# A change to a kernel

A Trainium2 kernel in raw Bass. Each change is traced through the code before it is run; then its result is given, and at the end why.

## The inputs

From the reference program:

~~~python
kernel_name = 'mk_decoder_preln_d2_seqx_r8_7fb845'
~~~

The reference program's inputs, by name, type and shape:

~~~text
x: float32 [64, 64, 256]
ctx_2048: float32 [64, 64, 256]
L0_attn_mu_r: float32 [256]
L0_attn_mu_k: float32 [256]
L0_attn_mu_v: float32 [256]
L0_attn_wkv_w: float32 [256]
L0_attn_wkv_u: float32 [256]
L0_attn_Wr: float32 [256, 256]
L0_attn_Wk: float32 [256, 256]
L0_attn_Wv: float32 [256, 256]
L0_attn_Wo: float32 [256, 256]
L0_xattn_w_in: float32 [192, 64]
L0_xattn_b_in: float32 [192]
L0_xattn_w_out: float32 [64, 64]
L0_xattn_b_out: float32 [64]
L0_xattn_w_ct: float32 [64, 64]
L0_xattn_b_ct: float32 [64]
L0_ffn_w_gate_up: float32 [2048, 256]
L0_ffn_w_proj: float32 [256, 1024]
L1_attn_Wq: float32 [256, 256]
L1_attn_bq: float32 [256]
L1_attn_Wk: float32 [256, 256]
L1_attn_bk: float32 [256]
L1_attn_Wv: float32 [256, 256]
L1_attn_bv: float32 [256]
L1_attn_Wo: float32 [256, 256]
L1_attn_bo: float32 [256]
L1_ffn_Wr: float32 [256, 8]
L1_ffn_Wg: float32 [8, 256, 256]
L1_ffn_Wu: float32 [8, 256, 256]
L1_ffn_Wd: float32 [8, 256, 256]
~~~

## The kernel

This version passes the check below. Parts that the changes do not touch are left out, as marked.

~~~python
from contextlib import ExitStack
import numpy as np
import concourse.bass as bass
from concourse import mybir
F32 = mybir.dt.float32
BF16 = mybir.dt.bfloat16
ALU = mybir.AluOpType
ACT = mybir.ActivationFunctionType
AX = mybir.AxisListType
P = 128
SEQS, T, D = 64, 64, 256
PAIRS = SEQS * T // P
NT = D // P
S2 = P // T
HW = 8
HD = T // HW
NH = 16
DH = D // NH
BAND = 64
WIN = P + BAND
# ... lines 21 to 23 left out
PARTS_R = 2
# ... lines 25 to 31 left out
C_BAND = C_H16 + 8
C_CAUSAL = C_BAND + 2 * WIN
# ... lines 34 to 43 left out
C_TOKEN = C_SPARE + BLOCKS
C_SELECT = C_TOKEN + 2 * (PAIRS // PARTS_R)
C_ALL = C_SELECT + 4 * P
def constant_table():
# ... lines 48 to 52 left out
    for mt in range(NT):
        i = mt * P + row[:, None]
        j = mt * BAND + np.arange(WIN)[None, :]
        c[:, C_BAND + mt * WIN:C_BAND + (mt + 1) * WIN] = np.where(abs(i - j) <= BAND, 0.0, -BIG)
# ... lines 57 to 64 left out
    for to in range(P):
        head, d = divmod(to, 8)
        g, b, a = head // 4, head // 2 % 2, head % 2
        c[32 * g + 16 * a + d, C_SELECT + b * P + to] = 1.0
        c[32 * g + 16 * a + 8 + d, C_SELECT + (2 + b) * P + to] = 1.0
# ... lines 70 to 78 left out
def nth(run, per, k):
    return run * per + k
def wait(eng, sem, value):
    if isinstance(value, int) and value <= 0:
        return
    eng.wait_ge(sem, value)
# ... lines 85 to 100 left out
        self.ps = ctx.enter_context(nc.psum_tensor("ps", [P, 8, 512], F32))
# ... lines 102 to 114 left out
def normalise(nc, v, core, out, p, width=1):
    last = None
    for w in range(width):
        last = nc.vector.tensor_scalar(out[:, w, :] if width > 1 else out,
# ... lines 119 to 123 left out
        self.core = core
# ... lines 125 to 139 left out
def load_x(core, x_dram, const_dram, first, others, zeros, tiles):
    nc = core.nc
    parts, each = 4, PAIRS // 4
    with ExitStack() as ctx:
# ... lines 144 to 154 left out
        with nc.Block() as block:
            @block.sync
            def _(sp):
                sp.dma_start(core.c[:], const_dram).then_inc(consts, 16)
                for to, of in first:
                    sp.dma_start(to, of).then_inc(weights[0], 16)
# ... lines 161 to 170 left out
            def _(a):
# ... lines 172 to 174 left out
                for i in range(1, len(tiles), 2):
                    a.wait_ge(turned, i + 1)
                    to, of = copy_tile(i)
                    nc.scalar.activation(to, of, ACT.Copy).then_inc(copied[1], 1)
# ... lines 179 to 193 left out
            def _(g):
                g.wait_ge(cleared, len(zeros))
                for to, of in others:
                    g.dma_start(to, of).then_inc(weights[1], 16)
# ... lines 198 to 204 left out
def wide_attention(core, name, ctx_dram, w=None, later=None):
    nc, c, ps = core.nc, core.c, core.ps
    banded = w is not None
    NHS = S2 * HW
    width = WIN if banded else D
    RING = 2
    LEAD = 3
# ... lines 212 to 219 stand in the diff
    PARTS = 3
    R_MAX = ROWS * HD
    R_ALL = R_MAX + PARTS
    MX = HW * NT
    LATER_FROM = 2
    later_loads, later_landed = later if later else ((), None)
    with ExitStack() as ctx:
# ... lines 227 to 238 left out
        qp = [[sb(f"qp{u}{s}", [P, HW, D], BF16) for s in range(S2)] for u in range(2)]
        kp = [[sb(f"kp{u}{s}", [P, HW, D], BF16) for s in range(S2)] for u in range(2)]
        mx = [sb(f"mx{s}", [P, MX]) for s in range(S2)]
# ... lines 242 to 244 left out
        ident16 = sb("ident16", [P, P], BF16)
# ... lines 246 to 248 left out
        o_sb = sb("o", [P, 2, D])
        rden = sb("rden", [P, D])
        on = sb("on", [P, D])
        if banded:
            band16 = sb("band16", [P, NT, WIN], BF16)
            masked = sb("masked", [P, NT, WIN], BF16)
# ... lines 255 to 264 left out
        scores, maxed, max_parts, max_turned, max_kept = (sem(n) for n in ("scores", "maxed", "max_parts", "max_turned", "max_kept"))
        scores_t, exped, multiplied, o_kept, aligned, normal = (sem(n) for n in ("scores_t", "exped", "multiplied", "o_kept", "aligned", "normal"))
        gated_mm, gated, out_mm = (sem(n) for n in ("gated_mm", "gated", "out_mm"))
        def idx(p, j):
            return nth(p, NHS, j)
        def run(p, s):
# ... lines 271 to 276 stand in the diff
            @block.sync
            def _(sp):
                def load_context(p, u):
                    if banded:
                        wait(sp, gated, 2 * (p - 1))
                        to = enc[u][:]
# ... lines 283 to 286 left out
                def store(p, u):
# ... lines 288 to 291 left out
                    at = 0
                    for part, n in Q_ROWS:
                        src = parts[:, 0, part, :].rearrange("p (a d) -> p a d", a=1).broadcast_to([P, n, D])
                        sp.dma_start(scratch[u][0, :, at:at + n, :], src).then_inc(stored[u], 16)
                        at += n
                    at = 0
                    for n in K_ROWS:
                        sp.dma_start(scratch[u][1, :, at:at + n, :], parts[:, 1, 0:n, :]).then_inc(stored[u], 16)
                        at += n
                def place(p, u, s):
                    if s == 0:
                        sp.wait_ge(stored[u], by_parity(p, u, 96))
                    wait(sp, scores_t, idx(p - 2, HW * (s + 1)))
                    for m, to in enumerate((qp, kp)):
# ... lines 306 to 308 left out
                def place_maxima(p, u, s):
                    sp.wait_ge(max_kept, run(p, s) + 1)
                    rows = qp[u][s][R_MAX:R_MAX + PARTS, :, :].rearrange("r h (m n) -> r (h m) n", n=P)
# ... lines 312 to 334 left out
                    load_context(2, 0)
                place_maxima(0, 0, 0)
                over(sp, PAIRS, step)
            @block.tensor
            def _(pe):
                def make_scores(p, u, j):
# ... lines 341 to 351 stand in the diff
                    if h == 0:
                        pe.wait_ge(rows_in[u][s], by_parity(p, u, 16))
                    wait(pe, exped, idx(p, j) - RING + 1)
                    for nt in range(NT):
                        lo = nt * BAND if banded else 0
                        out = ps[:, BANK_T + j % RING, nt * D:nt * D + width]
                        mm = nc.tensor.matmul(out, kp[u][s][0:R_ALL, h, nt * P:(nt + 1) * P], qp[u][s][0:R_ALL, h, lo:lo + width],
                                              start=True, stop=not banded)
                        if banded:
                            mm = nc.tensor.matmul(out, ident16[:], band16[:, nt, :], start=False, stop=True)
                    mm.then_inc(scores_t, 1)
                def multiply(p, u, part):
                    t, nt = divmod(part, NT)
                    if nt == 0:
                        pe.wait_ge(exped, idx(p, QUAD * (t + 1)))
                    if part == 0:
                        pe.wait_ge(vo_ready, p + 1)
                        wait(pe, o_kept, p)
                    first = t % 2 == 0 and nt == 0
                    q = slice(0, D) if first or not banded else slice(nt * BAND, nt * BAND + WIN)
                    for g in range(QUAD):
                        out = ps[g * COLS:(g + 1) * COLS, BANK_O, t // 2 * D + q.start:t // 2 * D + q.stop]
# ... lines 374 to 388 stand in the diff
                    wait(pe, max_kept, run(p - 2, 0) + 1)
                    nc.tensor.matmul(ps[:, BANK_PREP, 0:D], w["q"], xn[u][:], start=True, stop=True)
                    nc.tensor.matmul(ps[:, BANK_PREP, D:2 * D], w["k"], xn[u][:], start=True, stop=True).then_inc(projected, 1)
                def make_values(p, u):
                    wait(pe, max_kept, run(p, 0))
                    if banded:
                        if p == 0:
                            pe.wait_ge(qk_ready, 2)
                        for nt in range(NT):
                            mm = nc.tensor.matmul(ps[:, BANK_PREP, nt * P:(nt + 1) * P], xn[u][:, nt * P:(nt + 1) * P], w["v"],
                                                  start=True, stop=True)
                    else:
                        pe.wait_ge(landed[u], by_parity(p, u))
                        wait(pe, vo_ready, p)
                        for nt in range(NT):
                            mm = nc.tensor.transpose(ps[:, BANK_PREP, nt * P:(nt + 1) * P], qk[u][:, 1, nt * P:(nt + 1) * P], core.ident)
                    mm.then_inc(v_made, 1)
                def turn_maxima(p, s):
# ... lines 407 to 412 left out
                    nc.tensor.transpose(ps[:, BANK_PREP, 0:P // 2].bitcast(BF16), mparts[:], ident16[:]).then_inc(max_turned, 1)
                def gate_product(p):
                    pe.wait_ge(normal, nth(p, 3, 3))
                    wait(pe, fin.made, nth(p - 1, 3, 1))
                    nc.tensor.matmul(ps[:, BANK_END, 0:D], w["out"], on[:], start=True, stop=True).then_inc(gated_mm, 1)
                def out_product(p):
                    pe.wait_ge(gated, nth(p, 2, 2))
                    nc.tensor.matmul(ps[:, BANK_END, 0:D], w["ct"], y[:], start=True, stop=True).then_inc(out_mm, 1)
                def step(p, u, first, last):
                    for j in range(NHS):
                        ahead = next_head(p, u, j + RING)
                        if there(ahead[0]):
                            make_scores_t(*ahead)
                        ahead = next_head(p + 1, 1 - u, j + LEAD)
                        if there(ahead[0]):
                            make_scores(*ahead)
                        if j % 2 == 1 and j > 1:
# ... lines 430 to 437 stand in the diff
                            make_values(p + 1, 1 - u)
                        if not last and j == 8:
# ... lines 440 to 446 stand in the diff
                if banded:
                    project(0, 0)
                    project(1, 1)
                make_values(0, 0)
                pe.wait_ge(preset, 1)
# ... lines 452 to 456 left out
                    project(2, 0)
                for j in range(LEAD):
                    make_scores(1, 1, j)
                pe.wait_ge(k_preset, 16 * 2 * S2)
                for j in range(RING):
# ... lines 462 to 468 stand in the diff
            @block.vector
            def _(v):
                def maxima(p, j):
# ... lines 472 to 489 stand in the diff
                        wait(v, v_made, p - 1)
                        normalise(nc, v, core, xn[u][:], p).then_inc(normed, 1)
                    else:
# ... lines 493 to 499 stand in the diff
                def normal_o(p):
                    v.wait_ge(normal, nth(p, 3, 2))
                    if banded:
                        wait(v, gated_mm, p)
                    else:
                        wait(v, fin.made, nth(p - 1, 3, 1))
                    nc.vector.tensor_tensor(on[:], ps[:, BANK_N, 0:D], rden[:], ALU.mult).then_inc(normal, 1)
                def gate_by_context(p, u):
                    v.wait_ge(gated_mm, p + 1)
                    nc.vector.tensor_scalar(gate[:], ps[:, BANK_END, 0:D], w["b_out"], 0.0, ALU.add, ALU.max).then_inc(gated, 1)
# ... lines 510 to 512 left out
                def new_x(p, u):
                    if banded:
                        v.wait_ge(out_mm, p + 1)
                        nc.vector.scalar_tensor_tensor(out=core.x[:, p, :], in0=ps[:, BANK_END, 0:D], scalar=w["b_ct"],
                                                       in1=core.x[:, p, :], op0=ALU.add, op1=ALU.add).then_inc(fin.made, 1)
                    else:
                        v.wait_ge(normal, nth(p, 3, 3))
                        nc.vector.tensor_tensor(core.x[:, p, :], on[:], core.x[:, p, :], ALU.add).then_inc(fin.made, 1)
                    fin.statistics(nc, v, p)
                def values(p, u):
                    v.wait_ge(v_made, p + 1)
                    wait(v, multiplied, TURNS * (p - 1))
                    for nt in range(NT):
                        src = ps[:, BANK_PREP, nt * P:(nt + 1) * P].rearrange("p (g a d) -> p g a d", a=2, d=HD)
# ... lines 527 to 529 left out
                        if banded:
                            ins = nc.vector.tensor_tensor(out, src, w["b_v"].rearrange("p (g a d) -> p g a d", a=2, d=HD), ALU.add)
                        else:
                            ins = nc.vector.tensor_copy(out, src)
                    ins.then_inc(vo_ready, 1)
                def step(p, u, first, last):
                    for j in range(NHS):
                        ahead = next_head(p + 1, 1 - u, j + LEAD)
                        if there(ahead[0]):
                            maxima(ahead[0], ahead[2])
                        if j == 4 and not last:
# ... lines 541 to 551 stand in the diff
                        if j == 14 and not first and banded:
                            new_x(p - 1, 1 - u)
                normalise_q(0, 0)
                normalise_q(1, 1)
                nc.vector.memset(mparts[:], 0.0)
                ins = nc.vector.tensor_copy(ident16[:], core.ident)
                if banded:
                    ins = nc.vector.tensor_copy(band16[:].rearrange("p a b -> p (a b)"), c[:, C_BAND:C_BAND + NT * WIN])
                ins.then_inc(preset, 1)
                for u in range(2):
                    ins = nc.vector.memset(vs[u][:].rearrange("p a b c -> p (a b c)"), 0.0)
                ins.then_inc(preset, 1)
                v.wait_ge(preset, 2)
                for u in range(2):
                    for nt in range(NT):
                        base = vs[u][:, 0, nt, HD:2 * HD]
                        head = NT * COLS
                        ins = nc.vector.memset(bass.AP(base.tensor, base.offset, [list(base.ap[0]), [2 * head, NHS // 2], [head + 2 * HD, 2], [1, HD]]), 1.0)
                if banded:
                    for r in range(2 * QUAD):
                        for nt in range(NT):
                            lo = WIN if nt == 0 else 0
                            ins = nc.vector.memset(pr[r][:, nt, lo:lo + D - WIN], 0.0)
                ins.then_inc(preset, 1)
# ... lines 576 to 583 left out
                for half in range(2):
                    reciprocal_sums(PAIRS - 1, half)
# ... lines 586 to 590 left out
            def _(a):
                def exponentials(p, j):
                    a.wait_ge(scores_t, idx(p, j) + 1)
                    wait(a, multiplied, TURNS * p + 2 * (j // QUAD) - 2)
                    src = ps[:, BANK_T + j % RING, :].rearrange("p (a m) -> p a m", a=NT)[:, :, 0:width]
                    base = pr[j % (2 * QUAD)][:, 0, 0:width]
                    out = bass.AP(base.tensor, base.offset, [list(base.ap[0]), [D + (BAND if banded else 0), NT], [1, width]])
# ... lines 598 to 604 stand in the diff
                    wait(a, left_over, 2 * (p - 1))
                    nc.scalar.activation(qk[u][:, 0, :], ps[:, BANK_PREP, 0:D], ACT.Identity, bias=w["b_q"])
                    nc.scalar.activation(qk[u][:, 1, :], ps[:, BANK_PREP, D:2 * D], ACT.Identity, bias=w["b_k"]).then_inc(qk_ready, 1)
                def round_1(p, u):
                    if banded:
# ... lines 610 to 618 left out
                    nc.scalar.activation(parts[:, :, 1, :], rest[:], ACT.Copy).then_inc(rounded, 1)
                def keep_maxima(p, u, s):
                    a.wait_ge(max_turned, run(p, s) + 1)
                    if not (isinstance(p, int) and p < 1):
                        a.wait_ge(rows_in[1 - u][s], by_parity(p - 1, 1 - u, 16))
# ... lines 624 to 636 stand in the diff
                            if banded and j == 10:
                                projections(p + 3, 1 - u)
                            if j == (11 if banded else 7):
                                round_1(p + 3, 1 - u)
                            if j == (13 if banded else 9):
# ... lines 642 to 653 left out
                for j in range(RING):
                    exponentials(0, j)
                over(a, PAIRS, step)
                keep_o(PAIRS - 1)
            @block.gpsimd
            def _(g):
# ... lines 660 to 664 left out
                def split_maxima(p, s):
# ... lines 666 to 668 left out
                    g.wait_ge(maxed, idx(p, HW * (s + 1)))
                    nc.gpsimd.tensor_tensor(mparts[:, 0:MX], mx[s][:], one, ALU.mult).then_inc(max_parts, 1)
                    did(1)
                    nc.gpsimd.tensor_tensor(mrest[:], mx[s][:], mparts[:, 0:MX], ALU.subtract).then_inc(max_parts, 1)
# ... lines 673 to 676 left out
                def step(p, u, first, last):
# ... lines 678 to 685 left out
                    if 0 <= p - LATER_FROM < len(later_loads):
                        to, of = later_loads[p - LATER_FROM]
                        g.dma_start(to, of).then_inc(later_landed, 16)
                nc.gpsimd.memset(minus_one[:].rearrange("p h d -> p (h d)"), -1.0).then_inc(minus_made, 1)
                g.wait_ge(minus_made, 1)
                for u in range(2):
                    for s in range(S2):
                        g.dma_start(kp[u][s][R_MAX:R_MAX + PARTS, :, :], minus_one[:]).then_inc(k_preset, 16)
# ... lines 694 to 702 left out
def wide_weights(core, w, w_in, b_in, w_out, b_out, w_ct, b_ct, stage):
    loads, zeros, tiles = [], [], []
    def twice(n, of):
        nat = core.sb(f"wide_{n}_rows", [P, P], ctx=stage)
        zeros.append(nat[:])
        for s in range(S2):
            loads.append((nat[s * T:(s + 1) * T, s * T:(s + 1) * T], of))
# ... lines 710 to 716 left out
    col = lambda v, lo: v[lo:lo + T].rearrange("(p a) -> p a", a=1)
    for n, of, lo in (("b_q", b_in, 0), ("b_k", b_in, T), ("b_out", b_out, 0), ("b_ct", b_ct, 0)):
        for s in range(S2):
            loads.append((w[n][s * T:(s + 1) * T, :], col(of, lo)))
# ... lines 721 to 732 left out
def gated_mlp(core, name, chunks, gate_w, up_w, down_w, router=None, out_dram=None, landed=None):
    nc, c, ps = core.nc, core.c, core.ps
    moe = router is not None
    C = chunks
    BANK_G, BANK_D, BANK_X, BANK_L = 0, 2, 4, 5
    TURN, EVAC, ROUTE = (2, 3, 4) if moe else (0, 0, 2)
    with ExitStack() as ctx:
# ... lines 740 to 771 left out
        def idx(p, j):
            return nth(p, C, j)
        with nc.Block() as block:
            @block.tensor
            def _(pe):
# ... lines 777 to 782 left out
                def gate_up(p, u, j):
# ... lines 784 to 788 left out
                    wait(pe, hidden, 2 * (idx(p, j) - 1))
# ... lines 790 to 796 left out
                def down(p, u, j):
                    pe.wait_ge(hidden, 2 * (idx(p, j) + 1))
                    if moe:
                        wait(pe, added, idx(p, j) - 1)
                        bank, start, stop = BANK_D + j % 2, True, True
                    else:
                        if j == 0:
                            wait(pe, fin.made, nth(p - 2, 3, 1))
                        bank, start, stop = BANK_D + u, j == 0, j == C - 1
                    for ft in range(2):
                        mm = nc.tensor.matmul(ps[:, bank, 0:D], h[j % 2][:, ft * P:(ft + 1) * P], down_w(j, ft),
# ... lines 808 to 844 left out
            def _(a):
# ... lines 846 to 855 left out
                def tanh(p, j):
                    a.wait_ge(gu_made, idx(p, j) + 1)
# ... lines 858 to 881 left out
            def _(v):
                def make_hidden(p, j):
                    v.wait_ge(tanhed, idx(p, j) + 1)
                    nc.vector.scalar_tensor_tensor(out=tg[j % 2][:], in0=th[j % 2][:], scalar=1.0, in1=ps[:, BANK_G + j % 2, 0:D],
                                                   op0=ALU.add, op1=ALU.mult).then_inc(hidden, 1)
                    v.wait_ge(hidden, 2 * idx(p, j) + 1)
                    if not moe:
                        wait(v, downed, idx(p, j) - 1)
# ... lines 890 to 899 left out
                def add_expert(p, u, j):
                    v.wait_ge(downed, idx(p, j) + 1)
# ... lines 902 to 905 left out
                    else:
                        v.wait_ge(added, idx(p, j))
# ... lines 908 to 910 left out
                def route_max(p):
                    v.wait_ge(logits, p + 1)
                    nc.vector.tensor_reduce(lmax[:], ps[:, BANK_L, 0:E8], AX.X, ALU.max, negate=True).then_inc(routed, 1)
                def route(p, u):
                    v.wait_ge(route_exp, p + 1)
                    steps = [
# ... lines 917 to 922 left out
                        lambda: nc.vector.tensor_reduce(rank[:], ahead[:], AX.X, ALU.add),
                        lambda: nc.vector.scalar_tensor_tensor(out=chosen[:], in0=rank[:], scalar=1.5, in1=prob[:], op0=ALU.is_lt, op1=ALU.mult),
                        lambda: nc.vector.tensor_reduce(csum[:], chosen[:], AX.X, ALU.add),
# ... lines 926 to 938 left out
                def new_x(p, u):
                    v.wait_ge(inv_made, p + 1)
                    v.wait_ge(downed, idx(p, C))
# ... lines 942 to 984 left out
            if moe:
                @block.sync
                def _(sp):
                    def step(p, u, first, last):
                        sp.wait_ge(added, idx(p, C))
# ... lines 990 to 993 left out
            else:
                @block.gpsimd
                def _(g):
                    def step(p, u, first, last):
                        for j in range(C):
# ... lines 999 to 1001 left out
                            g.wait_ge(hidden, 2 * (idx(p, j) + 1))
# ... lines 1003 to 1028 left out
def ternary_weights(core, ctx, nat, landed):
    nc, ps = core.nc, core.ps
# ... lines 1031 to 1035 left out
    with ExitStack() as stage:
        sb = lambda n, shape, dt=F32: core.sb(f"tern_{n}", shape, dt, ctx=stage)
        half = sb("half", [P, sets, wide], BF16)
# ... lines 1039 to 1048 left out
        for r in range(gu_rows):
            for kt in range(NT):
                at = r * D + kt * P
                tiles.append((gu_t[:, kt, r * P:(r + 1) * P], at // wide, at % wide))
# ... lines 1053 to 1058 left out
        with nc.Block() as block:
            @block.vector
            def _(v):
                nc.vector.tensor_copy(ident[:], core.ident).then_inc(id_made, 1)
                for i in range(sets):
                    done = lambda k: v.wait_ge(steps, nth(i, PER, k))
                    v.wait_ge(halved, i + 1)
                    nc.vector.tensor_reduce(total[:], groups(half[:, i, :]), AX.X, ALU.add, apply_absolute_value=True).then_inc(steps, 1)
# ... lines 1067 to 1072 left out
                    nc.vector.tensor_tensor(groups(up[:]), groups(half[:, i, :]), spread(thr[:]), ALU.is_gt)
                    nc.vector.tensor_tensor(groups(dn[:]), groups(half[:, i, :]), spread(nthr[:]), ALU.is_lt).then_inc(steps, 1)
# ... lines 1075 to 1080 left out
            def _(g):
                for i in range(sets):
                    g.wait_ge(steps, nth(i, PER, PER))
                    wait(g, added, 2 * i)
                    nc.gpsimd.tensor_tensor(diff[:], wh[i % 2][:], half[:, i, :], ALU.subtract).then_inc(added, 1)
                    g.wait_ge(added, 2 * i + 1)
                    nc.gpsimd.tensor_tensor(quant[:, i, :], half[:, i, :], diff[:], ALU.add).then_inc(added, 1)
            @block.tensor
            def _(pe):
                pe.wait_ge(id_made, 1)
                for n, (_, i, at) in enumerate(tiles):
                    pe.wait_ge(added, 2 * (i + 1))
                    wait(pe, copied, n - 7)
                    nc.tensor.transpose(ps[:, n % 8, 0:P // 2].bitcast(BF16), quant[:, i, at:at + P], ident[:]).then_inc(turned, 1)
            @block.scalar
            def _(a):
                a.wait_ge(*landed)
                for i in range(sets):
                    nc.scalar.activation(half[:, i, :], nat[:, i, :], ACT.Copy).then_inc(halved, 1)
# ... lines 1100 to 1103 left out
def load_experts(core, ctx, wr, wg, wu, wd):
# ... lines 1105 to 1108 left out
    for t in range(NT):
        for m, of in enumerate((wg, wu)):
            loads.append((gu[:, t, :, m * D:(m + 1) * D], of[:, t * P:(t + 1) * P, :].rearrange("e k f -> k e f")))
        loads.append((down[:, t, :, :], wd[:, t * P:(t + 1) * P, :].rearrange("e k f -> k e f")))
    return (router, gu, down), loads
ROWS = BLOCKS * P
# ... lines 1115 to 1119 left out
        self.core = core
# ... lines 1121 to 1138 left out
def routed_experts(core, name, experts, regions, out_dram, landed, free):
    nc, c, ps = core.nc, core.c, core.ps
    router, gu, down = experts
    x_in, y_out = regions.x_in, regions.y_out
    PP = PAIRS // PARTS_R
# ... lines 1144 to 1147 left out
    BANK_G, BANK_X, BANK_H, BANK_D, BANK_L, BANK_P = 0, 2, 4, 5, 6, 7
# ... lines 1149 to 1163 left out
    EACH = PP // QUARTERS
    SUMMED = {BLOCKS + 14 + i: i for i in range(PP)}
    with ExitStack() as ctx:
# ... lines 1167 to 1174 left out
        first, second = (sb(n, [P, GROUPS, G, E8]) for n in ("first", "second"))
        sel = sb("sel", [P, GROUPS, G, E8], BF16)
        before, ones = (sb(n, [P, P], BF16) for n in ("before", "ones"))
# ... lines 1178 to 1182 left out
        at = [sb(f"at{k}", [P, PAIRS], I32) for k in range(2)]
# ... lines 1184 to 1208 left out
        def of(n):
# ... lines 1210 to 1228 left out
        with nc.Block() as block:
            @block.sync
            def _(sp):
                def load_block(n):
                    part, b = of(n)
# ... lines 1234 to 1245 left out
                def store_out(part, q):
                    at = part * PP + q * EACH
                    sp.wait_ge(summed, 2 * (at + EACH))
                    sp.dma_start(out_dram.rearrange("(n s) t d -> (s t) n d", s=S2)[:, at:at + EACH, :], core.x[:, at:at + EACH, :]).then_inc(left, 16)
# ... lines 1250 to 1260 left out
            def _(pe):
# ... lines 1262 to 1330 left out
                def expert_of(n):
                    part, b = of(n)
# ... lines 1333 to 1411 left out
            def _(v):
                tt = nc.vector.tensor_tensor
                wide = lambda t: t[:].rearrange("p (i a) -> p i a", a=1).broadcast_to([P, G, E8])
                rows = lambda bank: ps[:, bank, 0:G * E8].rearrange("p (i e) -> p i e", e=E8)
# ... lines 1416 to 1418 left out
                def less_maximum(g):
                    did = lambda k: v.wait_ge(routed, ROUTED * g + k)
                    v.wait_ge(logits, G * (g + 1))
                    nc.vector.tensor_reduce(lmax[:], rows(BANK_L), AX.X, ALU.max).then_inc(routed, 1)
                    did(1)
                    tt(z[:], rows(BANK_L), wide(lmax), ALU.subtract).then_inc(routed, 1)
                def ranks(g):
                    did = lambda k: v.wait_ge(routed, ROUTED * g + k)
                    v.wait_ge(route_exp, g + 1)
                    nc.vector.tensor_reduce(lsum[:], ex[:], AX.X, ALU.add).then_inc(routed, 1)
# ... lines 1429 to 1443 left out
                    nc.vector.tensor_reduce(rank[:], beats[:], AX.X, ALU.add).then_inc(routed, 1)
# ... lines 1445 to 1449 left out
                def choices(g):
# ... lines 1451 to 1453 left out
                    nc.vector.tensor_reduce(csum[:], chosen[:], AX.X, ALU.add).then_inc(routed, 1)
# ... lines 1455 to 1463 left out
                    nc.vector.tensor_reduce(row[0][:, mine, D + 1], t1[:], AX.X, ALU.add).then_inc(routed, 1)
                    did(19)
                    nc.vector.tensor_reduce(row[1][:, mine, D + 1], t2[:], AX.X, ALU.add).then_inc(routed, 1)
# ... lines 1467 to 1472 left out
                    nc.vector.tensor_reduce(at_f[0][:, mine], t1[:], AX.X, ALU.add).then_inc(routed, 1)
                    did(23)
                    nc.vector.tensor_reduce(at_f[1][:, mine], t2[:], AX.X, ALU.add).then_inc(routed, 1)
                def block_table(part):
# ... lines 1477 to 1486 left out
                    nc.vector.tensor_reduce(n_blocks[:], over_start[:], AX.X, ALU.add).then_inc(tabled, 1)
# ... lines 1488 to 1490 left out
                    nc.vector.tensor_reduce(ends[:], upto[:], AX.X, ALU.add).then_inc(tabled, 1)
# ... lines 1492 to 1495 left out
                    nc.vector.tensor_reduce(expert_f[:], past[:], AX.X, ALU.add).then_inc(tabled, 1)
# ... lines 1497 to 1506 left out
                    nc.vector.tensor_reduce(start[0][:], s1[:], AX.X, ALU.add).then_inc(tabled, 1)
                    did(12)
                    nc.vector.tensor_reduce(start[1][:], s2[:], AX.X, ALU.add).then_inc(tabled, 1)
# ... lines 1510 to 1514 left out
                    nc.vector.tensor_copy(at[0][:, mine], start[0][:]).then_inc(tabled, 1)
                    did(16)
                    nc.vector.tensor_copy(at[1][:, mine], start[1][:]).then_inc(tabled, 1)
# ... lines 1518 to 1571 left out
            def _(g):
                def scatter(p):
                    g.wait_ge(copied, p + 1)
                    for k in range(2):
                        g.indirect_dma_start(x_in[p // PP], bass.IndirectOffsetOnAxis(ap=at[k][:, p:p + 1], axis=0), row[k][:, p, :], None,
# ... lines 1577 to 1593 left out
def time_mixing(core, name, weights, mu, decay, bonus):
    nc, ps = core.nc, core.ps
    wr, wk, wv, wo = weights
    UNITS = PAIRS // 2
    Q = 2 * S2
    R = NT * Q
    L = T + 1
    NEG = -1e38
    BANK_X, BANK_R, BANK_K, BANK_V, BANK_O = 0, 1, 2, 3, 4
# ... lines 1603 to 1607 left out
    with ExitStack() as ctx:
# ... lines 1609 to 1615 left out
        kp = [sb(f"kp{u}", [P, R, L]) for u in range(2)]
# ... lines 1617 to 1627 left out
        projected, kept, maxima, diffs, exps, sums, share = (
            sem(n) for n in ("projected", "kept", "maxima", "diffs", "exps", "sums", "share"))
        out_mm, made, rstd = sem("out_mm"), sem("made"), sem("rstd")
        now = lambda t: t[:, :, 1:L]
        before = lambda t: t[:, :, 0:T]
# ... lines 1633 to 1636 left out
        with nc.Block() as block:
            @block.tensor
            def _(pe):
# ... lines 1640 to 1647 left out
                def project(q, u):
                    pe.wait_ge(x_ready, q + 1)
                    wait(pe, kept, nth(q, KEPT, 0))
                    for m, (w, bank) in enumerate(((wr, BANK_R), (wk, BANK_K), (wv, BANK_V))):
                        for ht in range(NT):
                            of = slice(ht * P, (ht + 1) * P)
# ... lines 1654 to 1660 left out
                def output(q, u):
                    pe.wait_ge(sums, nth(q, SUMS, 8))
# ... lines 1663 to 1680 left out
            def _(a):
# ... lines 1682 to 1685 left out
                def keep_products(q, u):
                    a.wait_ge(projected, q + 1)
                    wait(a, diffs, nth(q - 2, DIFFS, 4))
                    nc.scalar.activation(now(kp[u]), rows(BANK_K), ACT.Copy).then_inc(kept, 1)
                    wait(a, share, nth(q - 2, SHARE, 1))
                    nc.scalar.activation(vk[u][:], rows(BANK_V), ACT.Copy).then_inc(kept, 1)
                    wait(a, sums, nth(q - 2, SUMS, 6))
                    nc.scalar.activation(er[u][:], rows(BANK_R), ACT.Exp, scale=-1.0).then_inc(kept, 1)
                def exponentials(q):
                    a.wait_ge(diffs, nth(q, DIFFS, 1))
                    wait(a, sums, nth(q - 1, SUMS, 3))
                    for ht in range(NT):
                        ins = nc.scalar.activation(e1b[:, ht * Q:(ht + 1) * Q, 1:L], a1[:, ht * Q:(ht + 1) * Q, :], ACT.Exp, bias=wneg[:, ht:ht + 1])
                    ins.then_inc(exps, 1)
# ... lines 1700 to 1702 left out
                    wait(a, sums, nth(q - 1, SUMS, 4))
# ... lines 1704 to 1706 left out
                    for ht in range(NT):
                        ins = nc.scalar.activation(e2[:, ht * Q:(ht + 1) * Q, :], b2[:, ht * Q:(ht + 1) * Q, :], ACT.Exp, bias=bonus[:, ht:ht + 1])
                    ins.then_inc(exps, 1)
# ... lines 1710 to 1725 left out
            def _(v):
                def tt(out, x0, x1, op):
                    return nc.vector.tensor_tensor(out, x0, x1, op)
                def running_maxima(q, u):
                    v.wait_ge(kept, nth(q, KEPT, 1))
                    wait(v, diffs, nth(q - 1, DIFFS, 3))
                    nc.vector.tensor_tensor_scan(flat(top), flat(dec), flat(kp[u]), NEG, ALU.add, ALU.max).then_inc(maxima, 1)
                def output_maxima(q, u):
                    v.wait_ge(maxima, 2 * q + 1)
                    wait(v, diffs, nth(q - 1, DIFFS, 4))
                    for ht in range(NT):
                        r = slice(ht * Q, (ht + 1) * Q)
                        ins = nc.vector.scalar_tensor_tensor(out=pm[:, r, :], in0=kp[u][:, r, 1:L], scalar=bonus[:, ht:ht + 1],
                                                             in1=top[:, r, 0:T], op0=ALU.add, op1=ALU.max)
                    ins.then_inc(maxima, 1)
                def recurrence(q, u):
                    did = lambda k: v.wait_ge(sums, nth(q, SUMS, k))
                    v.wait_ge(exps, nth(q, EXPS, 2))
                    v.wait_ge(kept, nth(q, KEPT, 2))
                    tt(now(ev), now(e2b), vk[u][:], ALU.mult).then_inc(sums, 1)
                    did(1)
                    wait(v, share, nth(q - 1, SHARE, 2))
                    nc.vector.tensor_tensor_scan(flat(aa), flat(e1b), flat(ev), 0.0, ALU.mult, ALU.add).then_inc(sums, 1)
                    nc.vector.tensor_tensor_scan(flat(bb), flat(e1b), flat(e2b), 0.0, ALU.mult, ALU.add).then_inc(sums, 1)
                    v.wait_ge(exps, nth(q, EXPS, 3))
                    did(2)
                    tt(n1[:], e1[:], before(aa), ALU.mult).then_inc(sums, 1)
                    did(4)
                    v.wait_ge(share, nth(q, SHARE, 1))
                    tt(num[:], n1[:], n2[:], ALU.add).then_inc(sums, 1)
                def ratio(q, u):
                    did = lambda k: v.wait_ge(sums, nth(q, SUMS, k))
                    v.wait_ge(share, nth(q, SHARE, 3))
                    v.wait_ge(kept, nth(q, KEPT, 3))
                    nc.vector.scalar_tensor_tensor(out=flat(dd), in0=flat(er[u]), scalar=1.0, in1=flat(den), op0=ALU.add, op1=ALU.mult).then_inc(sums, 1)
                    did(6)
                    nc.vector.reciprocal(rd[:], dd[:]).then_inc(sums, 1)
                    did(7)
                    tt(y[u][:], flat(num), flat(rd), ALU.mult).then_inc(sums, 1)
                def new_x(q, u):
# ... lines 1766 to 1770 left out
                    for w in range(2):
                        ins = nc.vector.bn_stats(bst[:, w, :], core.x[:, 2 * q + w, :])
                    ins.then_inc(made, 1)
                    did(2)
                    for w in range(2):
                        ins = nc.vector.bn_aggr(core.stat[:, 2 * q + w, :], bst[:, w, :])
# ... lines 1777 to 1797 left out
                for ht in range(NT):
                    ins = nc.vector.tensor_scalar(dec[:, ht * Q:(ht + 1) * Q, :], dec[:, ht * Q:(ht + 1) * Q, :], wneg[:, ht:ht + 1], None, ALU.add)
# ... lines 1800 to 1804 left out
                for m, w in enumerate((wr, wk, wv)):
                    for kt in range(NT):
                        ins = nc.vector.tensor_scalar(w_now[m][:, kt, :], w[:, kt, :], mu[:, m, kt:kt + 1], None, ALU.mult)
                ins.then_inc(split, 1)
                v.wait_ge(split, 1)
                for m, w in enumerate((wr, wk, wv)):
                    ins = tt(w[:], w[:], w_now[m][:], ALU.subtract)
# ... lines 1812 to 1856 left out
def causal_attention(core, name, weights, b_q, b_k, b_v, b_o, regions):
    nc, c, ps = core.nc, core.c, core.ps
    wq, wk, wv, wo = weights
    HP = NH // 2
    HALF, FOUR = P // 2, 4
    VW = 2 * DH + 2
    BANK_X, BANK_QK, BANK_V, BANK_S, BANK_T, BANK_O = 0, 1, 2, 3, 5, 7
    PAIR_OF = [ht * 4 + 2 * r + a for r in range(2) for ht in range(NT) for a in range(2)]
    SM = 2
    with ExitStack() as ctx:
# ... lines 1867 to 1878 left out
        ident16, causal16 = sb("ident16", [P, P], BF16), sb("causal16", [P, T], BF16)
# ... lines 1880 to 1888 left out
        multiplied, summed, normal, o_turned, o_ready, out_mm, biased = (
# ... lines 1890 to 1892 left out
        with nc.Block() as block:
            @block.tensor
            def _(pe):
# ... lines 1896 to 1931 left out
                def attend(p, u):
                    pe.wait_ge(exped, p + 1)
                    wait(pe, copied, p)
                    for hp in range(HP):
                        bank, o = BANK_T + hp // 4, hp % 4 * P
# ... lines 1937 to 1984 left out
            def _(a):
# ... lines 1986 to 1989 left out
                def keep_qk(p, u):
# ... lines 1991 to 1994 left out
                    for ot_ in range(NT):
                        o = (NT + ot_) * P
                        for a4 in range(FOUR):
                            ins = nc.scalar.activation(kmask[u][:, ot_, a4, :], ps[:, BANK_QK, o:o + P], ACT.Identity,
# ... lines 1999 to 2008 left out
                def keep_o(p):
                    a.wait_ge(o_turned, p + 1)
                    nc.scalar.activation(ot[:].rearrange("p a b -> p (a b)"), ps[:, BANK_X, D:2 * D], ACT.Copy).then_inc(o_ready, 1)
# ... lines 2012 to 2029 left out
            def _(v):
                def values(p, u):
                    v.wait_ge(v_made, p + 1)
                    wait(v, multiplied, p - 1)
                    for s in range(S2):
                        of = slice(s * T, (s + 1) * T)
                        for h2 in range(2):
                            cols = lambda t: t.rearrange("p (h w) -> p h w", w=2 * DH)[:, :, h2 * DH:(h2 + 1) * DH]
                            ins = nc.vector.tensor_tensor(vb[u][h2 * T:(h2 + 1) * T, s, :, h2 * DH:(h2 + 1) * DH],
# ... lines 2039 to 2049 left out
                def normal_o(p):
                    v.wait_ge(multiplied, p + 1)
                    of = ps[:, BANK_O, 0:HP * VW].rearrange("p (h w) -> p h w", w=VW)
# ... lines 2053 to 2082 left out
                for u in range(2):
                    ins = nc.vector.memset(vb[u][:].rearrange("p a b c -> p (a b c)"), 0.0)
# ... lines 2085 to 2115 left out
        core = Core(nc, ctx)
# ... lines 2117 to 2164 left out
~~~

## The check

Each version is built for the chip and then run in the instruction-level simulator with its race detector on. The run must end, and the outputs must be finite and agree with the reference within bounds. A version can fail by a data race, a semaphore race, a deadlock, NaN or inf, wrong values, a read of memory that it has not written, or a refusal by the build. The simulator fills memory that was never written with NaN and refuses most reads of bytes that still belong to an earlier tile. The race detector takes semaphore waits and drains, with what follows from them, as order. Queue order serves between TensorE's matmuls and transposes, except in the row-tile case below; on another engine it does not order a compute instruction's write after an earlier compute instruction's read, whatever the distance. It also counts as data races, when nothing orders them, two engines on one PSUM bank and 32-partition quadrant, reads included; two matmuls from different row tiles of one tiling mode into one bank and quadrant; and two Pool instructions in which different Q7 cores both read or both write the same 16 partitions, the cores being counted from each operand's start partition. A wait on an engine's compute instruction covers its earlier compute instructions. Most reads of SBUF or PSUM bytes last written under another tensor's name are refused, padding included.

## Change 1, to the kernel above

~~~diff
--- before.py
+++ after.py
@@ -212,8 +212,10 @@
     QUAD = 4
     QUADS = NHS // QUAD
     COLS = P // QUAD
-    BANK_S, BANK_T, BANK_O, BANK_N, BANK_PREP, BANK_END = 0, 2, 4, 5, 6, 7
+    BANK_T, BANK_O, BANK_N, BANK_PREP, BANK_END = 2, 4, 5, 6, 7
     TURNS = 2 * QUADS
+    ALIGNED = 4, 5
+    SCORES = (0, 1) if banded else (0, 1, BANK_END)
     Q_ROWS = ((0, 3), (1, 2), (2, 1))
     K_ROWS = 3, 2, 1
     ROWS = 6
@@ -271,6 +273,8 @@
             return nth(p, S2, s)
         def there(p):
             return not (isinstance(p, int) and p >= PAIRS)
+        def masked_by_product(h):
+            return h % 2 == 1
         def next_head(p, u, j):
             return (p, u, j) if j < NHS else (p + 1, 1 - u, j - NHS)
         with nc.Block() as block:
@@ -341,11 +345,15 @@
                     s, h = divmod(j, HW)
                     if h == 0:
                         pe.wait_ge(placed[u][s], by_parity(p, u, 64))
-                    wait(pe, maxed, idx(p, j) - RING + 1)
+                    wait(pe, maxed, idx(p, j) - len(SCORES) + 1)
                     for mt in range(NT):
                         lo = mt * BAND if banded else 0
-                        mm = nc.tensor.matmul(ps[:, BANK_S + j % RING, mt * D:mt * D + width], qp[u][s][0:R_MAX, h, mt * P:(mt + 1) * P],
-                                              kp[u][s][0:R_MAX, h, lo:lo + width], start=True, stop=True)
+                        out = ps[:, SCORES[idx(p, j) % len(SCORES)], mt * D:mt * D + width]
+                        by_product = banded and masked_by_product(h)
+                        mm = nc.tensor.matmul(out, qp[u][s][0:R_MAX, h, mt * P:(mt + 1) * P],
+                                              kp[u][s][0:R_MAX, h, lo:lo + width], start=True, stop=not by_product)
+                        if by_product:
+                            mm = nc.tensor.matmul(out, ident16[:], band16[:, mt, :], start=False, stop=True)
                     mm.then_inc(scores, 1)
                 def make_scores_t(p, u, j):
                     s, h = divmod(j, HW)
@@ -374,15 +382,16 @@
                         mm = nc.tensor.matmul(out, vs[u][:, QUAD * g + t, nt, :], pr[(QUAD * t + g) % (2 * QUAD)][:, nt, q],
                                               start=first, stop=(t % 2 == 1 and nt == NT - 1), tile_position=(0, g * COLS))
                     mm.then_inc(multiplied, 1)
-                def align(p):
-                    pe.wait_ge(o_kept, p + 1)
-                    wait(pe, normal, nth(p - 1, 3, 3))
-                    for sums in range(2):
-                        for half in range(2):
-                            at = C_SELECT + (2 * sums + half) * P
-                            mm = nc.tensor.matmul(ps[:, BANK_N, sums * D:(sums + 1) * D], c[:, at:at + P], o_sb[:, half, :],
-                                                  start=(half == 0), stop=(half == 1))
-                    mm.then_inc(aligned, 1)
+                def align(p, quarter):
+                    sums, half = 1 - quarter // 2, quarter % 2
+                    if quarter == 0:
+                        pe.wait_ge(o_kept, p + 1)
+                        wait(pe, normal, nth(p - 1, 3, 3))
+                    at = C_SELECT + (2 * sums + half) * P
+                    mm = nc.tensor.matmul(ps[:, BANK_N, sums * D:(sums + 1) * D], c[:, at:at + P], o_sb[:, half, :],
+                                          start=(half == 0), stop=(half == 1))
+                    if half == 1:
+                        mm.then_inc(aligned, 1)
                 def project(p, u):
                     pe.wait_ge(normed, p + 1)
                     wait(pe, qk_ready, p)
@@ -430,8 +439,9 @@
                             multiply(p, u, (j - 3) // 2)
                         elif j == 1 and not first:
                             multiply(p - 1, 1 - u, TURNS - 1)
-                        if j == 4 and not first:
-                            align(p - 1)
+                        if j in ALIGNED and not first:
+                            for half in range(2):
+                                align(p - 1, 2 * ALIGNED.index(j) + half)
                         if j == 0:
                             turn_maxima(p, 1)
                         if not last and j == 3:
@@ -440,7 +450,7 @@
                             turn_maxima(p + 1, 0)
                         if banded and j == 10 and there(p + 3):
                             project(p + 3, 1 - u)
-                        if banded and not first and j == 10:
+                        if banded and not first and j == 11:
                             gate_product(p - 1)
                         if banded and not first and j == 13:
                             out_product(p - 1)
@@ -462,7 +472,8 @@
                     make_scores_t(0, 0, j)
                 over(pe, PAIRS, step)
                 multiply(PAIRS - 1, 1, TURNS - 1)
-                align(PAIRS - 1)
+                for quarter in range(4):
+                    align(PAIRS - 1, quarter)
                 if banded:
                     gate_product(PAIRS - 1)
                     out_product(PAIRS - 1)
@@ -472,18 +483,19 @@
                     s, h = divmod(j, HW)
                     if h == 0:
                         wait(v, max_parts, nth(run(p - 1, s), 4, 4))
-                    if banded:
+                    if banded and not masked_by_product(h):
                         wait(v, maxed, idx(p, j))
                     v.wait_ge(scores, idx(p, j) + 1)
-                    if banded:
+                    bank = SCORES[idx(p, j) % len(SCORES)]
+                    if banded and not masked_by_product(h):
                         nc.vector.memset(tick[:], 0.0)
                         for mt in range(NT):
                             ins = nc.vector.tensor_tensor_reduce(
-                                out=masked[:, mt, :], in0=ps[:, BANK_S + j % RING, mt * D:mt * D + WIN], in1=band16[:, mt, :],
+                                out=masked[:, mt, :], in0=ps[:, bank, mt * D:mt * D + WIN], in1=band16[:, mt, :],
                                 scale=1.0, scalar=-BIG, op0=ALU.add, op1=ALU.max, accum_out=mx[s][:, h * NT + mt:h * NT + mt + 1])
                     else:
-                        ins = nc.vector.tensor_reduce(mx[s][:, h * NT:(h + 1) * NT], ps[:, BANK_S + j % RING, :].rearrange("p (m n) -> p m n", m=NT),
-                                                      AX.X, ALU.max)
+                        of = ps[:, bank, :].rearrange("p (m n) -> p m n", m=NT)[:, :, 0:width]
+                        ins = nc.vector.tensor_reduce(mx[s][:, h * NT:(h + 1) * NT], of, AX.X, ALU.max)
                     ins.then_inc(maxed, 1)
                 def normalise_q(p, u):
                     if banded:
@@ -493,7 +505,7 @@
                         wait(v, left_over, 2 * (p - 1))
                         normalise(nc, v, core, qk[u][:, 0, :], p).then_inc(normed, 1)
                 def reciprocal_sums(p, half):
-                    v.wait_ge(aligned, p + 1)
+                    v.wait_ge(aligned, nth(p, 2, 2))
                     wait(v, normal, nth(p - 1, 3, 3))
                     x = slice(half * P, (half + 1) * P)
                     nc.vector.reciprocal(rden[:, x], ps[:, BANK_N, D + half * P:D + (half + 1) * P]).then_inc(normal, 1)
@@ -541,11 +553,11 @@
                             values(p + 1, 1 - u)
                         if j == (5 if banded else 3) and there(p + 3):
                             normalise_q(p + 3, 1 - u)
-                        if j in (6, 7) and not first:
-                            reciprocal_sums(p - 1, j - 6)
-                        if j == 8 and not first:
+                        if j in (7, 8) and not first:
+                            reciprocal_sums(p - 1, j - 7)
+                        if j == 9 and not first:
                             normal_o(p - 1)
-                        if j == 10 and not first and not banded:
+                        if j == 11 and not first and not banded:
                             new_x(p - 1, 1 - u)
                         if j == 11 and not first and banded:
                             gate_by_context(p - 1, 1 - u)
@@ -598,7 +610,7 @@
                     nc.scalar.activation(out, src, ACT.Exp, scale=HD ** -0.5).then_inc(exped, 1)
                 def keep_o(p):
                     a.wait_ge(multiplied, TURNS * (p + 1))
-                    wait(a, aligned, p)
+                    wait(a, aligned, nth(p, 2, 0))
                     nc.scalar.activation(o_sb[:].rearrange("p a b -> p (a b)"), ps[:, BANK_O, :], ACT.Copy).then_inc(o_kept, 1)
                 def projections(p, u):
                     a.wait_ge(projected, p + 1)
@@ -624,13 +636,13 @@
                     nc.scalar.activation(mrow[s][:], ps[0:PARTS * MX, BANK_PREP, 0:P // 2].bitcast(BF16), ACT.Copy).then_inc(max_kept, 1)
                 def step(p, u, first, last):
                     for j in range(NHS):
+                        if j == 2 and not first:
+                            keep_o(p - 1)
                         ahead = next_head(p, u, j + RING)
                         if there(ahead[0]):
                             exponentials(ahead[0], ahead[2])
                         if j == 0:
                             keep_maxima(p, u, 1)
-                        if j == 2 and not first:
-                            keep_o(p - 1)
                         if j == 8 and not last:
                             keep_maxima(p + 1, 1 - u, 0)
                         if there(p + 3):
~~~

### Trace

1. Hunks in order.
 - Constants: `BANK_S` goes; `ALIGNED = 4, 5`; `SCORES` is banks (0, 1) when banded, (0, 1, 7) otherwise.
 - `masked_by_product(h)`: odd heads.
 - PE `make_scores`: bank from `SCORES[idx % len]`, wait on `maxed` loosened by ring length, a second matmul of `ident16` by `band16` for odd banded heads.
 - PE `align`: four quarters, `aligned` rises twice per pair.
 - PE step: quarters at j=4 and 5; `gate_product` moves from j=10 to 11; tail runs four quarters.
 - DVE `maxima`: odd banded heads take `tensor_reduce` over `0:width`, without the `maxed` wait or `tick`.
 - DVE: `reciprocal_sums` waits 2(p+1) on `aligned`, moves to j=7, 8; `normal_o` to 9; non-banded `new_x` to 11.
 - ACT: `keep_o` waits `nth(p, 2, 0)` on `aligned` and moves ahead of `exponentials` at j=2.

2. Is the bank index a Python integer? `over` is left out. Pool's step evaluates `later_loads[p - LATER_FROM]`, and the scatter uses `x_in[p // PP]`, both list indexing by the pair. That points to unrolled integers. PE and DVE use the same expression `SCORES[idx(p, j) % len(SCORES)]`. With NHS=16 and three banks: (0,0) gives bank 0, (0,2) bank 7, (0,15) bank 0, (1,0) is 16%3=1, (31,15) is 511%3=1. The ring runs on across pairs without a repeat. With two banks, 16p is even, so the banks are as before.

3. Is a score bank overwritten before it is read? For idx=n in the ring of three, the earlier user is n-3, read by the maximum that brings `maxed` to n-2. The wait is n-3+1 = n-2. At n=3 it is 1, and n≤2 is skipped by `wait`. With two banks it is n-1, as needed. This closes bytes and bank conflict alike, since each bank has one PE writer and one DVE reader.

4. Is bank 7 otherwise used when not banded? `gate_product` and `out_product` are called only under `banded`; `gate_by_context` likewise, and `new_x` in the else branch reads `on` and `core.x`. Transposes and values use `BANK_PREP`=6, T uses 2 and 3, O 4, N 5. The printed lines leave bank 7 free.

5. Does the mask product accumulate properly? For mt=0: start=True writes columns 0:192, then start=False adds onto 0:192, whose bits are set. For mt=1: start=True clears the whole bank's bits (the Trainium skill, PSUM page, on the zero region), sets 256:448, then adds there. Group 0 is already complete, and data is kept. The product is ident.T @ band16[:, mt, :], shape [128, 192], the same table that DVE added before. Rows i=mt*128+row and columns mt*64+n match `lo = mt * BAND` in `kp`.

6. Do K=48 and K=128 in one bank make a row-tile conflict? R_MAX is 6*8=48, starting at partition 0, a smaller row tile than the full array's. The check names different row tiles of one tiling mode; these are two modes, both starting at row 0. TensorE queue order then serves: the page on TensorE says matmuls start and complete in program order.

7. Are `ident16` and `band16` written before the first odd head? DVE writes both before `ins.then_inc(preset, 1)`; the wait covers the earlier copy too. PE has `pe.wait_ge(preset, 1)` in the prologue before the printed `make_scores(1, 1, j)`. The pair-0 calls must lie in lines left out between 452 and 456, after that wait; before it only `project` and `make_values` stand. DVE reaches `preset` after two `normalise_q` calls whose v_made waits are 0 or less, so no cycle.

8. DVE maximum of odd heads. `of` is [128, 2, 256] cut to 192 when banded, so the unwritten columns 192:256 and 448:512 are not read. Output [128, 2] goes to `mx` columns 2h, 2h+1, the columns `accum_out` would have taken.

9. Does the dropped `maxed` wait open a write-after-write? Odd heads write neither `masked` nor `tick`. Head 2 waits `maxed` ≥ idx(p,2), which covers head 0's memset, reduces and `masked` writes. Columns of `mx[s]` in pair p were last read by Pool in p-1, and head 0 waits `max_parts` for that; head 1 is behind that wait on DVE. Pool in turn waited for all eight heads of p-1. Closed.

10. Align. Quarter 0: sums=1, half=0, start. Quarter 1: sums=1, half=1, stop, inc to 2p+1. Quarter 2: sums=0, start. Quarter 3: inc to 2p+2. Could quarter 2's start spoil sums=1? It clears bits only, and sums=1 is complete. Could DVE read bank 5 while quarters 2 and 3 write? `v.wait_ge(aligned, nth(p, 2, 2))` waits for both. Reciprocals use columns D on, written with sums=1; `normal_o` uses 0:D, sums=0. The table index 2*sums+half is unchanged.

11. `o_sb` reuse: `keep_o(p)` waits 2p, all quarters of p-1 done. For p=0 it is skipped; for p=31 it is 62, reached in step 31 at j=5. The tail align takes `aligned` to 64, which the tail's `reciprocal_sums(31, half)` needs. Quarter 0 still waits `o_kept` and `normal` 3p before bank 5 is rewritten, and the later quarters stand behind it.

12. Deadlock from `keep_o` first? At step p, j=2, it needs multiplied 8p, given by PE at j=1. PE up to there needs exped 16p+2 for `make_scores_t(p, 3)`, from head 1, issued by ACT earlier. `turn_maxima(p, 1)` precedes ACT's `keep_maxima` at j=0. `exponentials(p, 4)` itself waits 8p+2*1-2 = 8p, the same value, so nothing new is demanded. PE j=3 part 0 waits `o_kept` p, and PE j=3's scores_t wants head 3's exp, issued at ACT j=1.

13. Deadlock around the moved gate? PE j=11: `make_scores(p+1, 14)` needs maximum 12, DVE j=9, ahead of `normal_o` in the same iteration. `gate_product` needs normal 3p, now given at DVE j=9. DVE j=11 does maximum 14 (scored before the gate on PE) and then waits `gated_mm`. PE j=13 makes head (p+2, 0), needing maximum 14, done before the gate work, then waits `gated`. DVE j=14 waits `out_mm`. Each wait looks backward.

14. DVE j=7 waits both align halves, the later issued on PE at j=5. PE there wants `make_scores(p+1, 8)`, needing maximum 6 when banded (DVE j=3), less with three banks. `values` at DVE j=4 wants PE j=3. `project` at PE j=10 wants `normalise_q` at DVE j=5. No cycle. Non-banded `new_x` at j=11 still precedes the next pair's `normal_o`, which waits `fin.made`.

15. Weighing: no fault was found. Riskiest is the score bank ring with bank 7, closed by `wait(pe, maxed, idx(p, j) - len(SCORES) + 1)`; next the mask product, closed by the sliced `of` and the preset wait. What remains is in lines left out, such as `over` and the prologue. The forecast is a pass.

Verdict before the run: it passes the check (chance of passing: 88 in 100).

### Result

The version passed the check. It also gave the right result on a Trainium2 chip.

## Why change 1 passed

A near version failed with a data race:

~~~text
PsumBankConflict: PSUM bank conflict (core 0): DVE READ(ps) and the earlier PE WRITE(ps) both use PSUM bank 5, partitions 0-31, and nothing orders them: the earlier instruction is PE instruction #846 and engine DVE is only synchronized with PE instructions through #834.
Prior Instruction I-3608 :  PE Matmult out=[dt.float32@ps_set+2560:[[4096, 128], [1, 256]]] in=[dt.float32@xattn0_o_set+256:[[512, 128], [1, 256]], dt.float32@const_sb_set+1225:[[1609, 128], [1, 128]]] start_tensor_calc=False stop_tensor_calc=True tile_size=(128, 128) tile_position=(0, 0)  update:S[xattn0_aligned]++1
[cut]
~~~

From that version to this one:

~~~diff
--- before.py
+++ after.py
@@ -215,5 +215,5 @@
     BANK_T, BANK_O, BANK_N, BANK_PREP, BANK_END = 2, 4, 5, 6, 7
     TURNS = 2 * QUADS
-    ALIGNED = 4, 5, 6, 7
+    ALIGNED = 4, 5
     SCORES = (0, 1) if banded else (0, 1, BANK_END)
     Q_ROWS = ((0, 3), (1, 2), (2, 1))
@@ -441,5 +441,6 @@
                             multiply(p - 1, 1 - u, TURNS - 1)
                         if j in ALIGNED and not first:
-                            align(p - 1, ALIGNED.index(j))
+                            for half in range(2):
+                                align(p - 1, 2 * ALIGNED.index(j) + half)
                         if j == 0:
                             turn_maxima(p, 1)
@@ -505,5 +506,5 @@
                         normalise(nc, v, core, qk[u][:, 0, :], p).then_inc(normed, 1)
                 def reciprocal_sums(p, half):
-                    v.wait_ge(aligned, nth(p, 2, 1))
+                    v.wait_ge(aligned, nth(p, 2, 2))
                     wait(v, normal, nth(p - 1, 3, 3))
                     x = slice(half * P, (half + 1) * P)
@@ -511,5 +512,4 @@
                 def normal_o(p):
                     v.wait_ge(normal, nth(p, 3, 2))
-                    v.wait_ge(aligned, nth(p, 2, 2))
                     if banded:
                         wait(v, gated_mm, p)
@@ -554,6 +554,6 @@
                         if j == (5 if banded else 3) and there(p + 3):
                             normalise_q(p + 3, 1 - u)
-                        if j in (6, 7) and not first:
-                            reciprocal_sums(p - 1, j - 6)
+                        if j in (7, 8) and not first:
+                            reciprocal_sums(p - 1, j - 7)
                         if j == 9 and not first:
                             normal_o(p - 1)
~~~

The easiest place to break was bank 5, `BANK_N`, where four products land and `aligned` now rises twice a pair: to 2p+1 once the sums in columns D:2D are complete, and to 2p+2 once columns 0:D are. `reciprocal_sums` reads only D:2D, so 2p+1 would satisfy the data dependence. It does not satisfy the bank: PE's last two products still write columns 0:D of it. `v.wait_ge(aligned, nth(p, 2, 2))` holds DVE until all four are done.

The near version waited `nth(p, 2, 1)` there and kept the wait for 2 only in `normal_o`. Its message names a DVE read and a PE write at `ps_set+2560`, which is 5*512, column 0 of bank 5, with the stationary operand at 1225 and `o_set+256`. That is the product with sums=0, half=1, which raises `aligned` the second time. DVE was synchronized only through #834, the write is #846. The DVE read is likely a reciprocal, since `normal_o` waited for the second count.

The rule is in the message and in the Trainium skill's PSUM page: two engines on one bank and 32-partition quadrant collide even at disjoint columns. The other new sharing, the score ring, is kept by `wait(pe, maxed, idx(p, j) - len(SCORES) + 1)`.

The trace in hindsight. The forecast was right. Step 10 decided it: it asked whether DVE could read bank 5 while the last two quarters write, and closed that with the wait for 2p+2, the very line the near version lacked. Step 3 closed the score ring; its n-2 for three banks and n-1 for two recount correctly, as do the 8p, 16p+2 and 62 of steps 11 and 12. Step 2 inferred unrolled integers because `over` is left out, and step 7 placed the first pair's score products in left-out lines; the pass settles both doubts as far as the check goes. The chip result was right as well.

To carry over. When a PE product into one PSUM bank is split so that a reader can start on finished columns, check that the reader's wait covers every write to that bank and quadrant that PE does not itself hold until the read is done, not only the columns it reads.
